# A change to a kernel

A Trainium2 kernel in Tile for eight cores. Each change is traced through the code before it is run; then its result is given, and at the end why.

## The inputs

From the reference program:

~~~python
kernel_name = 'mk_prb_d1_jaxref_r4_2d5e0e'
~~~

The reference program's inputs, by name, type and shape, before any split over the cores:

~~~text
L0_attn_x: bfloat16 [2, 2048, 512]
L0_attn_Wq: bfloat16 [16, 32, 32]
L0_attn_Wdkv: bfloat16 [16, 128, 32]
L0_attn_Wuk: bfloat16 [16, 128, 32]
L0_attn_Wuv: bfloat16 [16, 128, 32]
L0_attn_ln_g: bfloat16 [16, 128]
L0_attn_ln_b: bfloat16 [16, 128]
L0_attn_Wo_h: bfloat16 [16, 32, 32]
L0_attn_Wo: bfloat16 [512, 512]
L0_attn_bo: bfloat16 [512]
L0_ffn_gate_w: bfloat16 [512, 8]
L0_ffn_gate_b: bfloat16 [8]
L0_ffn_expert_w: bfloat16 [8, 512, 512]
L0_ffn_expert_b: bfloat16 [8, 512]
~~~

## The kernel

This version passes the check below.

~~~python
import math
import concourse.bass as bass
from concourse import mybir
F32 = mybir.dt.float32
BF = mybir.dt.bfloat16
AF = mybir.ActivationFunctionType
ALU = mybir.AluOpType
AX = mybir.AxisListType
ET = mybir.EngineType
RG = [list(range(8))]
EPS = 1e-5
NB = 15
I32 = mybir.dt.uint32
def input_shard_spec():
    hd = ("core_a", "core_b")
    return {
        "L0_attn_x": ("hbm", None, None),
        "L0_attn_Wq": (hd, None, None),
        "L0_attn_Wdkv": (hd, None, None),
        "L0_attn_Wuk": (hd, None, None),
        "L0_attn_Wuv": (hd, None, None),
        "L0_attn_ln_g": (hd, None),
        "L0_attn_ln_b": (hd, None),
        "L0_attn_Wo_h": (hd, None, None),
    }
def kernel(tc, ins, outs):
    from contextlib import ExitStack
    with ExitStack() as ctx:
        _body(ctx, tc, ins, outs)
def _body(ctx, tc, ins, outs):
    nc = tc.nc
    x = ins["L0_attn_x"]
    out = outs[0]
    const = ctx.enter_context(tc.sbuf_pool(name="const", bufs=1))
    work = ctx.enter_context(tc.sbuf_pool(name="work", bufs=3))
    pp = ctx.enter_context(tc.sbuf_pool(name="pp", bufs=8))
    ps_sc = ctx.enter_context(tc.psum_pool(name="ps_sc", bufs=3))
    ps_acc = ctx.enter_context(tc.psum_pool(name="ps_acc", bufs=1))
    ps_f = ctx.enter_context(tc.psum_pool(name="ps_f", bufs=1))
    xb = [const.tile([128, 4, 512], BF, name=f"xb{c}") for c in range(4)]
    def load_xb(c, eng=None, n0=0, n1=4):
        (eng or nc.sync).dma_start(
            out=xb[c][:, n0:n1, :],
            in_=x[0, 512 * c + 128 * n0 : 512 * c + 128 * n1, :].rearrange("(n p) d -> p n d", p=128),
        )
    def wload(name, pat, shape, eng=None):
        t = const.tile(shape, BF, name=name)
        (eng or nc.sync).dma_start(out=t[:], in_=pat)
        return t
    load_xb(0, nc.sync, 0, 2)
    pid = nc.partition_id()
    bsel = pid % 2
    gsel = pid // 2
    xo_all = const.tile([128, 4, 512], BF, name="xo_all")
    nc.scalar.dma_start(
        out=xo_all[:].rearrange("p c (o d) -> p c o d", o=1),
        in_=x[0, :, :].rearrange("(c g p) d -> p c g d", c=4, p=128)[:, :, bass.ds(gsel, 1), :],
    )
    nc.scalar.preload_act_table_set("natural_log_exp_and_others")
    wd = wload("wd", ins["L0_attn_Wdkv"][:, :, :].rearrange("h l d -> l h d"), [128, 4, 32])
    g4 = wload("g4", ins["L0_attn_ln_g"][:, :], [4, 128])
    load_xb(0, nc.sync, 2, 4)
    wuk = wload("wuk", ins["L0_attn_Wuk"][:, :, :].rearrange("h l d -> l h d"), [128, 4, 32])
    wq = wload("wq", ins["L0_attn_Wq"][:, :, :].rearrange("h i j -> (h i) j"), [128, 32])
    wuv = wload("wuv", ins["L0_attn_Wuv"][:, :, :].rearrange("h l d -> l h d"), [128, 4, 32])
    woh = wload("woh", ins["L0_attn_Wo_h"][:, :, :].rearrange("h i j -> (h i) j"), [128, 32])
    b4 = wload("b4", ins["L0_attn_ln_b"][:, :], [4, 128])
    load_xb(1)
    bo = wload("bo", ins["L0_attn_bo"][:].partition_broadcast(128), [128, 512])
    gw = wload("gw", ins["L0_ffn_gate_w"][:, :].rearrange("(k p) e -> p k e", p=128), [128, 4, 8])
    gb = wload("gb", ins["L0_ffn_gate_b"][:].partition_broadcast(128), [128, 8])
    ew = ins["L0_ffn_expert_w"]
    eb_in = ins["L0_ffn_expert_b"]
    wo = wload("wo", ins["L0_attn_Wo"][:, :].rearrange("(n p) f -> p n f", p=128), [128, 4, 512])
    wst = ctx.enter_context(tc.sbuf_pool(name="wst", bufs=4))
    dram = ctx.enter_context(tc.tile_pool(name="dram", bufs=1, space=bass.MemoryType.DRAM))
    XN = dram.tile([512, 512], BF, name="XN")
    Y = dram.tile([128 * NB, 512], BF, name="Y")
    def bulk_loads():
        gate = const.tile([128, 24], F32, name="bulk_gate")
        nc.sync.dma_start(out=gate[:], in_=mr[:].rearrange("p n k -> p (n k)"))
        load_xb(2)
        load_xb(3)
    ctx.enter_context(tc.manual_schedule(engines={ET.PE, ET.Activation, ET.DVE, ET.Pool, ET.SP}))
    ident = const.tile([128, 128], BF, name="ident")
    nc.gpsimd.memset(ident[:], 0.0)
    nc.gpsimd.affine_select(
        out=ident[:], in_=ident[:], compare_op=ALU.not_equal, fill=1.0, base=0,
        pattern=[[-1, 128]], channel_multiplier=1,
    )
    epst = const.tile([128, 1], F32, name="epst")
    nc.vector.memset(epst[:], EPS)
    bm = const.tile([128, 128], BF, name="bm")
    nc.vector.memset(bm[:], 0.0)
    bm4 = const.tile([128, 4], BF, name="bm4")
    nc.vector.memset(bm4[:], 0.0)
    for h in range(4):
        nc.vector.memset(bm[32 * h : 32 * h + 32, 32 * h : 32 * h + 32], 1.0)
        nc.vector.memset(bm4[32 * h : 32 * h + 32, h : h + 1], 1.0)
    ones = const.tile([128, 128], BF, name="ones")
    nc.vector.memset(ones[:], 1.0)
    cen = const.tile([128, 128], BF, name="cen")
    nc.vector.tensor_scalar(cen[:], ident[:], 1.0, -1.0 / 128, ALU.mult, ALU.add)
    rev8 = const.tile([128, 8], F32, name="rev8")
    thr = const.tile([128, 4], F32, name="thr")
    blkid = const.tile([128, NB], F32, name="blkid")
    io128 = const.tile([128, 128], F32, name="io128")
    pcol = const.tile([128, 1], F32, name="pcol")
    ccol = const.tile([128, 8], F32, name="ccol")
    lowe = const.tile([128, 8, 8], F32, name="lowe")
    tri = const.tile([128, 128], BF, name="tri")
    def routing_consts():
        def io(t, pattern, base=0, cm=0):
            nc.gpsimd.iota(t, pattern, base=base, channel_multiplier=cm, allow_small_or_imprecise_dtypes=True)
        io(rev8[:], [[-1, 8]], base=8)
        io(thr[:], [[128, 4]])
        io(blkid[:], [[1, NB]])
        io(io128[:], [[1, 128]])
        io(pcol[:], [[0, 1]], cm=1)
        io(ccol[:].rearrange("p (k c) -> p k c", k=2), [[0, 2], [1, 4]])
        io(lowe[:], [[1, 8], [-1, 8]])
        nc.gpsimd.tensor_scalar(lowe[:], lowe[:], 0.0, None, ALU.is_gt)
        nc.gpsimd.affine_select(
            out=tri[:], in_=ones[:], compare_op=ALU.is_gt, fill=0.0, base=0, pattern=[[1, 128]],
            channel_multiplier=-1,
        )
    xnT = const.tile([128, 2048], BF, name="xnT")
    kT = const.tile([128, 2048], BF, name="kT")
    qT = const.tile([128, 2048], BF, name="qT")
    V = const.tile([128, 16, 4, 33], BF, name="V")
    mv = const.tile([128, 4, 2], F32, name="mv")
    rr = const.tile([128, 4], F32, name="rr")
    rl = const.tile([128, 4], F32, name="rl")
    mvo = const.tile([128, 3, 2], F32, name="mvo")
    rlo = const.tile([128, 3], F32, name="rlo")
    mro = const.tile([128, 3, 2], F32, name="mro")
    mo4 = const.tile([128, 4, 2], F32, name="mo4")
    mre = const.tile([128, 8, 6], F32, name="mre")
    mr = const.tile([128, 12, 2], F32, name="mr")
    xn = const.tile([128, 16, 128], BF, name="xn")
    kk = const.tile([128, 16, 4, 32], BF, name="kk")
    pr = const.tile([128, 2048], BF, name="pr")
    snd = [const.tile([128, 8, 128], BF, name=f"snd{e}") for e in range(4)]
    rcv = [const.tile([128, 8, 128], BF, name=f"rcv{e}") for e in range(4)]
    res = [const.tile([128, 512], BF, name=f"res{e}") for e in range(4)]
    evp = ctx.enter_context(tc.sbuf_pool(name="evp", bufs=2))
    evr = {}
    def scratch():
        return ps_sc.tile([128, 2, 512], F32, name="sc", tag="sc")
    def sF():
        return ps_f.tile([128, 512], F32, name="ft", tag="ft")[:]
    def sA():
        return ps_acc.tile([128, 512], F32, name="acc", tag="acc")[:]
    def sS():
        return scratch()[:, 0, :]
    def st_stats(n):
        st = work.tile([128, 6], F32, name="st")
        nc.vector.bn_stats(st[:], xb[n // 4][:, n % 4, :])
        nc.vector.bn_aggr(mv[:, n, :], st[:])
    def st_rsq(n0, n1):
        nc.scalar.activation(rl[:, n0:n1], mv[:, n0:n1, 1], AF.Ln, bias=epst[:])
        nc.scalar.activation(rr[:, n0:n1], rl[:, n0:n1], AF.Exp, scale=-0.5)
    def so_stats(c):
        st = work.tile([128, 6], F32, name="st")
        nc.vector.bn_stats(st[:], xo_all[:, c, :])
        nc.vector.bn_aggr(mvo[:, c - 1, :], st[:])
    def so_rsq():
        nc.vector.tensor_copy(mro[:, :, 0], mvo[:, :, 0])
        nc.scalar.activation(rlo[:], mvo[:, :, 1], AF.Ln, bias=epst[:])
        nc.scalar.activation(mro[:, :, 1], rlo[:], AF.Exp, scale=-0.5)
    def so_gather():
        with tc.collective(replica_groups=RG, shared_outs=[mre[:]], sems=1) as cc:
            (sem,) = cc.sems
            inc = cc.remote_dma_broadcast_einops(
                mre[:], mro[:].rearrange("p c k -> p (c k)"), remote_sem=sem, repeat="R p f -> S p R f"
            )
            cc.wait_inc(sem, inc, acquire=[mre[:]])
    def so_pick():
        nc.vector.tensor_copy(
            mr[:].rearrange("p (c g) k -> p g c k", c=3),
            mre[:].rearrange("p (g b) (c k) -> p g b c k", b=2, c=3)[:, :, bass.ds(bsel, 1), :, :].rearrange(
                "p g b c k -> p g (b c) k"
            ),
        )
    def st_xn(n0, n1, eng=None):
        for n in range(n0, n1):
            m_, r_ = (mv[:, n, 0:1], rr[:, n : n + 1]) if n < 4 else (mr[:, n - 4, 0:1], mr[:, n - 4, 1:2])
            (eng or nc.vector).tensor_scalar(
                xn[:, n, :], xb[n // 4][:, n % 4, bass.ds(gsel * 128, 128)], m_, r_,
                ALU.subtract, ALU.mult,
            )
    def st_B(n0, n1, bank, cp=None):
        t = bank.bitcast(BF)
        for n in range(n0, n1):
            nc.tensor.transpose(t[:, 128 * (n - n0) : 128 * (n - n0) + 128], xn[:, n, :], ident[:])
        return lambda: (cp or nc.vector.tensor_copy)(xnT[:, 128 * n0 : 128 * n1], t[:, 0 : 128 * (n1 - n0)])
    def st_C1(n0, n1, bank):
        cs = slice(128 * n0, 128 * n1)
        t = bank[:, 0 : 128 * (n1 - n0)]
        nc.tensor.matmul(t, Gb[:], xnT[:, cs], start=True, stop=True)
        return lambda: nc.vector.tensor_tensor(pr[:, cs], t, xnT[:, cs], ALU.mult)
    def st_C2(n0, n1, bank, cp=None):
        cs = slice(128 * n0, 128 * n1)
        t = bank[:, 0 : 128 * (n1 - n0)]
        nc.tensor.matmul(t, Qb[:], xnT[:, cs], start=True, stop=True)
        return lambda: (cp or nc.vector.tensor_copy)(qT[:, cs], t)
    vcs = {}
    def st_D(n0, n1, bank):
        m = 4 * (n1 - n0)
        for n in range(n0, n1):
            nc.tensor.matmul(
                bank[:, 4 * (n - n0) : 4 * (n - n0) + 4], pr[:, 128 * n : 128 * n + 128], bm4[:],
                start=True, stop=True,
            )
        def post():
            vc = work.tile([128, 16], F32, name="vc")
            nc.vector.tensor_scalar(vc[:, 0:m], bank[:, 0:m], 0.0, EPS, ALU.max, ALU.add)
            vcs[n0] = vc
        return post
    rks = {}
    def st_rk(n0, n1):
        m = 4 * (n1 - n0)
        vl = work.tile([128, 16], F32, name="vl")
        rk = work.tile([128, 16], F32, name="rk")
        nc.scalar.activation(vl[:, 0:m], vcs[n0][:, 0:m], AF.Ln)
        nc.scalar.activation(rk[:, 0:m], vl[:, 0:m], AF.Exp, scale=-0.5)
        rks[n0] = rk
    def st_kk(n0, n1, eng):
        m = 4 * (n1 - n0)
        eng.tensor_tensor(
            kk[:, n0:n1, :, :].rearrange("p n h d -> p (n h) d"),
            xn[:, n0:n1, :].rearrange("p n (h d) -> p (n h) d", h=4),
            rks[n0][:, 0:m].unsqueeze(2).broadcast_to([128, m, 32]), ALU.mult,
        )
    def st_E(n0, n1, bank, cp=None):
        t = bank.bitcast(BF)
        for n in range(n0, n1):
            nc.tensor.transpose(
                t[:, 128 * (n - n0) : 128 * (n - n0) + 128],
                kk[:, n, :, :].rearrange("p h d -> p (h d)"), ident[:],
            )
        return lambda: (cp or nc.vector.tensor_copy)(kT[:, 128 * n0 : 128 * n1], t[:, 0 : 128 * (n1 - n0)])
    def st_F(n0, n1, bank, cp=None):
        m = n1 - n0
        for n in range(n0, n1):
            nc.tensor.matmul(
                bank[:, 128 * (n - n0) : 128 * (n - n0) + 128], kT[:, 128 * n : 128 * n + 128], Nb[:],
                start=True, stop=True,
            )
        return lambda: (cp or nc.vector.tensor_copy)(
            V[:, n0:n1, :, 0:32], bank[:, 0 : 128 * m].rearrange("p (n h e) -> p n h e", n=m, h=4)
        )
    def scores(u, j, sa, sb):
        for i in range(2):
            kt = 2 * j + i
            q0 = 256 * u + (128 if (j == u and i == 1) else 0)
            n = 256 * (u + 1) - q0
            for h in range(4):
                hs = slice(32 * h, 32 * h + 32)
                nc.tensor.matmul(
                    (sa, sb)[h // 2][:, h % 2, 256 * i : 256 * i + n],
                    kT[hs, 128 * kt : 128 * kt + 128], qT[hs, q0 : q0 + n],
                    start=True, stop=True, tile_position=(32 * h, 0),
                )
    def exps(u, j, sa, sb, mid=None):
        W = 512 if j < u else 384
        P = []
        for s_ in (sa, sb):
            if mid and s_ is sb:
                mid()
            t = pp.tile([128, 2, 512], BF, name="P", tag="P")
            nc.scalar.activation(t[:, :, 0:W], s_[:, :, 0:W], AF.Exp)
            P.append(t)
        if j == u:
            for t in P:
                v = t[:].rearrange("p h (i c) -> p h i c", i=2)[:, :, :, 0:128]
                nc.gpsimd.affine_select(
                    out=v, in_=v, pattern=[[0, 2], [0, 2], [1, 128]], compare_op=ALU.is_ge, fill=0.0,
                    base=0, channel_multiplier=-1,
                )
        return P
    groups = [(u, j) for u in range(8) for j in [u] + list(range(u))]
    G = len(groups)
    SA = {}
    SB = {}
    P = {}
    fbase = const.tile([128, 4, 512], F32, name="fbase")
    xnr = const.tile([128, 4, 512], BF, name="xnr")
    xoT = const.tile([128, 4, 512], BF, name="xoT")
    S8 = const.tile([128, 8], F32, name="S8")
    lg = const.tile([128, 4, 8], F32, name="lg")
    oh = const.tile([128, 2, 4, 8], F32, name="oh")
    Mb = const.tile([128, 4, 8], BF, name="Mb")
    Mc = const.tile([128, 5, 8], BF, name="Mc")
    slot = const.tile([128, 8], F32, name="slot")
    slot_i = const.tile([128, 8], I32, name="slot_i")
    tok_i = const.tile([128, NB], I32, name="tok_i")
    eb_i = const.tile([128, NB], mybir.dt.int32, name="eb_i")
    rh = const.tile([128, 8, 2, NB], BF, name="rh")
    ohl = const.tile([128, 8, 128], BF, name="ohl")
    def own_stats():
        nc.vector.tensor_copy(mo4[:, 0, 0:1], mv[:, :, 0][:, bass.ds(gsel, 1)])
        nc.vector.tensor_copy(mo4[:, 0, 1:2], rr[:, bass.ds(gsel, 1)])
        nc.vector.tensor_copy(mo4[:, 1:4, :], mro[:])
    def own_base(c):
        nc.gpsimd.tensor_tensor(fbase[:, c, :], xo_all[:, c, :], bo[:], ALU.add)
    def own_norm(c):
        nc.vector.tensor_scalar(
            xnr[:, c, :], xo_all[:, c, :], mo4[:, c, 0:1], mo4[:, c, 1:2], ALU.subtract, ALU.mult
        )
    def own_store():
        nc.sync.dma_start(out=XN[:, :].rearrange("(c p) d -> p c d", p=128), in_=xnr[:])
    def own_T(c, bank, cp=None):
        t = bank.bitcast(BF)
        for k in range(4):
            nc.tensor.transpose(t[:, 128 * k : 128 * k + 128], xo_all[:, c, 128 * k : 128 * k + 128], ident[:])
        return lambda: (cp or nc.vector.tensor_copy)(xoT[:, c, :], t[:, 0:512])
    def gate_mm(bank):
        for k in range(4):
            nc.tensor.matmul(bank[:, 32:40], ones[:], gw[:, k, :], start=(k == 0), stop=(k == 3))
        for c in range(4):
            for k in range(4):
                nc.tensor.matmul(
                    bank[:, 8 * c : 8 * c + 8], xoT[:, c, 128 * k : 128 * k + 128], gw[:, k, :],
                    start=(k == 0), stop=(k == 3),
                )
        def post():
            tt = nc.vector.tensor_tensor
            mu = mo4[:, :, 0:1].broadcast_to([128, 4, 8])
            nc.vector.tensor_copy(S8[:], bank[:, 32:40])
            t0 = work.tile([128, 4, 8], F32, name="rt0")
            tt(t0[:], S8[:].unsqueeze(1).broadcast_to([128, 4, 8]), mu, ALU.mult)
            tt(lg[:], bank[:, 0:32].rearrange("p (c e) -> p c e", c=4), t0[:], ALU.subtract)
        return post
    def bcl(ap, n):
        return ap.unsqueeze(2).broadcast_to([ap.shape[0], ap.shape[1], n])
    rev_b = rev8[:].unsqueeze(1).broadcast_to([128, 4, 8])
    def route_top(k):
        tt = nc.vector.tensor_tensor
        if k == 0:
            tt(lg[:], lg[:], mo4[:, :, 1:2].broadcast_to([128, 4, 8]), ALU.mult)
            tt(lg[:], lg[:], gb[:].unsqueeze(1).broadcast_to([128, 4, 8]), ALU.add)
        else:
            nc.vector.scalar_tensor_tensor(lg[:], oh[:, 0], -1e30, lg[:], ALU.mult, ALU.add)
        m = work.tile([128, 4], F32, name="rm")
        nc.vector.reduce_max(m[:], lg[:], axis=AX.X)
        q = work.tile([128, 4, 8], F32, name="rq")
        tt(q[:], lg[:], bcl(m[:], 8), ALU.is_equal)
        tt(q[:], q[:], rev_b, ALU.mult)
        i_ = work.tile([128, 4], F32, name="ri")
        nc.vector.reduce_max(i_[:], q[:], axis=AX.X)
        tt(oh[:, k], rev_b, bcl(i_[:], 8), ALU.is_equal)
        if k == 1:
            tt(Mb[:], oh[:, 0], oh[:, 1], ALU.add)
            nc.vector.memset(Mc[:, 0, :], 0.0)
            for c in range(4):
                tt(Mc[:, c + 1, :], Mc[:, c, :], Mb[:, c, :], ALU.add)
    def rank_mm(bank):
        R = bank[:, 0:32]
        nc.tensor.matmul(R, tri[:], Mb[:].rearrange("p c e -> p (c e)"), start=True, stop=False)
        nc.tensor.matmul(R, ones[:], Mc[:, 0:4, :].rearrange("p c e -> p (c e)"), start=False, stop=True)
        nc.tensor.matmul(bank[:, 32:40], ones[:], Mc[:, 4, :], start=True, stop=True)
        def post():
            tt = nc.vector.tensor_tensor
            q = work.tile([128, 8, 4], F32, name="rc")
            tt(q[:], bcl(bank[:, 32:40], 4), thr[:].unsqueeze(1).broadcast_to([128, 8, 4]), ALU.is_gt)
            nb = work.tile([128, 8], F32, name="rnb")
            nc.vector.reduce_sum(nb[:], q[:], axis=AX.X)
            up = work.tile([128, 8, 8], F32, name="rup")
            tt(up[:], lowe[:], nb[:].unsqueeze(1).broadcast_to([128, 8, 8]), ALU.mult)
            cx = work.tile([128, 8], F32, name="rcx")
            nc.vector.reduce_sum(cx[:], up[:], axis=AX.X)
            sf = work.tile([128, 4, 8], F32, name="rsf")
            nc.vector.scalar_tensor_tensor(
                sf[:], cx[:].unsqueeze(1).broadcast_to([128, 4, 8]), 128.0, R.rearrange("p (c e) -> p c e", c=4),
                ALU.mult, ALU.add,
            )
            for k in range(2):
                t = work.tile([128, 4, 8], F32, name="rst")
                tt(t[:], oh[:, k], sf[:], ALU.mult)
                nc.vector.reduce_sum(slot[:, 4 * k : 4 * k + 4], t[:], axis=AX.X)
            tt(nb[:], nb[:], cx[:], ALU.add)
            eq = work.tile([128, NB, 8], F32, name="req")
            tt(eq[:], bcl(blkid[:], 8), nb[:].unsqueeze(1).broadcast_to([128, NB, 8]), ALU.is_ge)
            ebf = work.tile([128, NB], F32, name="rebf")
            nc.vector.reduce_sum(ebf[:], eq[:], axis=AX.X)
            nc.vector.tensor_scalar(eb_i[:], ebf[:], 7.0, None, ALU.min)
            nc.vector.tensor_copy(slot_i[:], slot[:])
        return post
    def route_inv():
        tt = nc.vector.tensor_tensor
        hi_i = work.tile([128, 8], I32, name="rhi")
        nc.vector.tensor_scalar(hi_i[:], slot_i[:], 7, None, ALU.logical_shift_right)
        hi = work.tile([128, 8], F32, name="rhf")
        nc.vector.tensor_copy(hi[:], hi_i[:])
        lo = work.tile([128, 8], F32, name="rlo_")
        nc.vector.scalar_tensor_tensor(lo[:], hi[:], -128.0, slot[:], ALU.mult, ALU.add)
        tt(ohl[:], bcl(lo[:], 128), io128[:].unsqueeze(1).broadcast_to([128, 8, 128]), ALU.is_equal)
        oq = work.tile([128, 8, NB], F32, name="roq")
        tt(oq[:], bcl(hi[:], NB), blkid[:].unsqueeze(1).broadcast_to([128, 8, NB]), ALU.is_equal)
        nc.vector.tensor_scalar(rh[:, :, 0, :], oq[:], pcol[:], None, ALU.mult)
        tt(rh[:, :, 1, :], oq[:], bcl(ccol[:], NB), ALU.mult)
    def inv_mm(bank):
        for k in range(8):
            nc.tensor.matmul(
                bank[:, 0 : 2 * NB], ohl[:, k, :], rh[:, k, :, :].rearrange("p a b -> p (a b)"),
                start=(k == 0), stop=(k == 7),
            )
        def post():
            t1 = work.tile([128, NB], F32, name="rt1")
            nc.vector.tensor_copy(t1[:], bank[:, 0:NB])
            nc.vector.scalar_tensor_tensor(tok_i[:], bank[:, NB : 2 * NB], 128.0, t1[:], ALU.mult, ALU.add)
        return post
    we, be, xg, xgT, ft = {}, {}, {}, {}, {}
    def blk_load(i):
        e_ = nc.sync.value_load(eb_i[0:1, i : i + 1], min_val=0, max_val=7)
        we[i] = wst.tile([128, 4, 512], BF, name="we", tag="we")
        nc.sync.dma_start(
            out=we[i][:].rearrange("p (x k) o -> p x k o", x=1),
            in_=ew[bass.ds(e_, 1), :, :].rearrange("e (k p) o -> p e k o", p=128),
        )
        be[i] = wst.tile([128, 512], BF, name="be", tag="be")
        nc.sync.dma_start(
            out=be[i][:], in_=eb_in[bass.ds(e_, 1), :].rearrange("e o -> (e o)").partition_broadcast(128)
        )
    def blk_gather(i):
        xg[i] = wst.tile([128, 512], BF, name="xg", tag="xg")
        nc.gpsimd.indirect_dma_start(
            xg[i][:], None, XN[:, :], bass.IndirectOffsetOnAxis(ap=tok_i[:, i : i + 1], axis=0)
        )
    def blk_T(i, bank):
        t = bank.bitcast(BF)
        for k in range(4):
            nc.tensor.transpose(t[:, 128 * k : 128 * k + 128], xg[i][:, 128 * k : 128 * k + 128], ident[:])
        xgT[i] = wst.tile([128, 512], BF, name="xgT", tag="xgT")
        return lambda: nc.vector.tensor_copy(xgT[i][:], t[:, 0:512])
    def blk_mm(i):
        ft[i] = sF()
        for k in range(4):
            nc.tensor.matmul(
                ft[i], xgT[i][:, 128 * k : 128 * k + 128], we[i][:, k, :], start=(k == 0), stop=(k == 3)
            )
    def blk_post(i):
        z = work.tile([128, 512], BF, name="z")
        nc.vector.tensor_tensor(z[:], ft.pop(i), be[i][:], ALU.add)
        y = work.tile([128, 512], BF, name="y")
        nc.vector.tensor_scalar(y[:], z[:], 0.0, None, ALU.max)
        nc.sync.dma_start(out=Y[128 * i : 128 * i + 128, :], in_=y[:])
    yg = const.tile([128, 8, 512], BF, name="yg")
    def comb_gather(c):
        for k in range(2):
            nc.gpsimd.indirect_dma_start(
                yg[:, 4 * k + c, :], None, Y[:, :], bass.IndirectOffsetOnAxis(ap=slot_i[:, 4 * k + c : 4 * k + c + 1], axis=0)
            )
    def comb_add(c):
        t = work.tile([128, 512], F32, name="ysum")
        nc.vector.tensor_tensor(t[:], yg[:, c, :], yg[:, 4 + c, :], ALU.add)
        nc.vector.scalar_tensor_tensor(fbase[:, c, :], t[:], 0.5, fbase[:, c, :], ALU.mult, ALU.add)
    woT = const.tile([128, 4, 512], BF, name="woT")
    def prep_wo(k, bank):
        t = bank.bitcast(BF)
        for n in range(4):
            nc.tensor.transpose(t[:, 128 * n : 128 * n + 128], wo[:, n, 128 * k : 128 * k + 128], ident[:])
        return lambda: nc.vector.tensor_copy(woT[:, k, :], t[:, 0:512])
    def pv(u, j, P_, acc, first):
        for i in range(2):
            kt = 2 * j + i
            for h in range(4):
                for qb in range(2):
                    if j == u and i == 1:
                        if qb == 0:
                            continue
                        c0 = 256
                    else:
                        c0 = 256 * i + 128 * qb
                    nc.tensor.matmul(
                        acc[:, qb, h, :], P_[h // 2][:, h % 2, c0 : c0 + 128], V[:, kt, h, :],
                        start=(first and i == 0 and h == 0 and qb == 0), stop=(j == u - 1 or u == 0),
                        skip_group_check=True,
                    )
    fo = {}
    def finish_dve(u, acc):
        rd = work.tile([128, 8], F32, name="rd")
        av = acc.rearrange("p b h e -> p (b h) e")
        nc.vector.reciprocal(rd[:], av[:, :, 32])
        o = work.tile([128, 8, 32], BF, name="o")
        nc.vector.tensor_tensor(
            o[:], av[:, :, 0:32], rd[:].unsqueeze(2).broadcast_to([128, 8, 32]), ALU.mult
        )
        fo[u] = o
    def finish_T(u, bank):
        t = bank.bitcast(BF)
        of = fo[u][:].rearrange("p (b h) e -> p b (h e)", b=2)
        for b in range(2):
            nc.tensor.transpose(t[:, 128 * b : 128 * b + 128], of[:, b, :], ident[:])
        h = 2 * (u % 2)
        return lambda: nc.vector.tensor_scalar(
            snd[u // 2][:].rearrange("p (g b) q -> p g b q", b=2)[:, h : h + 2, bass.ds(bsel, 1), :],
            t[:, 0:256].rearrange("p (g b q) -> p g b q", g=2, b=1),
            cvT[:], None, ALU.add,
        )
    def exchange(e):
        with tc.collective(replica_groups=RG, shared_outs=[rcv[e][:]], sems=1) as cc:
            (sem,) = cc.sems
            inc = cc.remote_dma_broadcast_einops(
                rcv[e][:], snd[e][:].rearrange("p s q -> p (s q)"), remote_sem=sem,
                rearrange="R p (S q) -> S p R q",
            )
            cc.wait_inc(sem, inc, acquire=[rcv[e][:]])
    def outproj(e, bank):
        rv = rcv[e][:].rearrange("p (g b) q -> p g b q", b=2)
        for g in range(4):
            nc.tensor.matmul(
                bank, rv[:, g, bass.ds(bsel, 1), :].rearrange("p b q -> p (b q)"), woT[:, g, :],
                start=(g == 0), stop=(g == 3),
            )
        return lambda: nc.vector.tensor_tensor(res[e][:], bank, fbase[:, e, :], ALU.add)
    def gather(e):
        evr[e] = evp.tile([128, 8, 512], BF, name="evr", tag="evr")
        with tc.collective(replica_groups=RG, shared_outs=[evr[e][:]], sems=1) as cc:
            (sem,) = cc.sems
            inc = cc.remote_dma_broadcast_einops(
                evr[e][:], res[e][:], remote_sem=sem, repeat="R p f -> S p R f"
            )
            cc.wait_inc(sem, inc, acquire=[evr[e][:]])
        for b in range(2):
            nc.sync.dma_start(
                out=out[b, 512 * e : 512 * e + 512, :].rearrange("(g q) d -> q g d", q=128),
                in_=evr[e][:].rearrange("p (g b) d -> p g b d", b=2)[:, :, b, :],
            )
    nc.gpsimd.memset(V[:, :, :, 32:33], 1.0)
    for e in range(4):
        nc.gpsimd.memset(snd[e][:], 0.0)
    st_stats(0)
    st_stats(1)
    st_rsq(0, 2)
    p = sF()
    nc.tensor.matmul(p[:, 0:128], cen[:], wd[:].rearrange("p h d -> p (h d)"), start=True, stop=True)
    wc = const.tile([128, 128], BF, name="wc")
    nc.scalar.copy(wc[:], p[:, 0:128])
    p2 = sA()
    nc.tensor.matmul(p2[:, 0:4], g4[:], ident[0:4, 0:4], start=True, stop=True)
    gbT = const.tile([128, 8], BF, name="gbT")
    nc.scalar.copy(gbT[:, 0:4], p2[:, 0:4])
    st_xn(0, 2)
    def masked(bank, lhsT, rhs, name, scale=1.0):
        nc.tensor.matmul(bank[:, 0:128], lhsT, rhs, start=True, stop=True)
        t = const.tile([128, 128], BF, name=name)
        nc.vector.scalar_tensor_tensor(t[:], bank[:, 0:128], scale, bm[:], ALU.mult, ALU.mult)
        return t
    def blk(src, name):
        t = const.tile([128, 4, 32], BF, name=name)
        nc.gpsimd.tensor_tensor(
            t[:], src[:].unsqueeze(1).broadcast_to([128, 4, 32]),
            bm[:].rearrange("p (h d) -> p h d", h=4), ALU.mult,
        )
        return t[:].rearrange("p h d -> p (h d)")
    def transp(bank, src, name):
        qb = bank.bitcast(BF)
        nc.tensor.transpose(qb[:, 0:128], src, ident[:])
        t = const.tile([128, 128], BF, name=name)
        nc.scalar.copy(t[:], qb[:, 0:128])
        return t
    wq_b = blk(wq, "wq_b")
    woh_b = blk(woh, "woh_b")
    Gb = masked(sS(), wc[:], wc[:], "Gb", 1.0 / 128)
    b = st_B(0, 2, sS(), nc.scalar.copy)
    wcg = const.tile([128, 4, 32], BF, name="wcg")
    nc.vector.tensor_tensor(
        wcg[:], wc[:].rearrange("p (h d) -> p h d", h=4),
        gbT[:, 0:4].unsqueeze(2).broadcast_to([128, 4, 32]), ALU.mult,
    )
    wcgf = wcg[:].rearrange("p h d -> p (h d)")
    b()
    st_stats(2)
    wqT = transp(sS(), wq_b, "wqT")
    T1 = masked(sA(), wuk[:].rearrange("p h d -> p (h d)"), wcgf, "T1")
    b = st_C1(0, 2, sF())
    b()
    st_stats(3)
    q = sS()
    nc.tensor.matmul(q[:, 0:128], wqT[:], T1[:], start=True, stop=True)
    Qb = const.tile([128, 128], BF, name="Qb")
    nc.scalar.mul(Qb[:], q[:, 0:128], 1.0 / math.sqrt(128.0))
    b = st_D(0, 2, sS())
    b()
    st_rk(0, 2)
    b = st_C2(0, 2, sS(), nc.scalar.copy)
    b()
    st_rsq(2, 4)
    so_stats(1)
    st_kk(0, 2, nc.vector)
    b = st_E(0, 2, sF())
    st_xn(2, 4)
    b()
    so_stats(2)
    SA[0] = scratch()
    SB[0] = scratch()
    scores(*groups[0], SA[0], SB[0])
    so_stats(3)
    def mid0():
        so_rsq()
        so_gather()
    P[0] = exps(*groups[0], SA[0], SB[0], mid0)
    b = st_B(2, 4, sA())
    b()
    T2 = masked(sF(), wuv[:].rearrange("p h d -> p (h d)"), wcgf, "T2")
    b = st_C1(2, 4, sS())
    b()
    b = st_C2(2, 4, sA())
    b()
    b = st_D(2, 4, sF())
    b()
    st_rk(2, 4)
    wohT = transp(sS(), woh_b, "wohT")
    own_stats()
    st_kk(2, 4, nc.vector)
    b = st_E(2, 4, sA())
    b()
    so_pick()
    bulk_loads()
    st_xn(4, 8)
    q = sF()
    nc.tensor.matmul(q[:, 0:128], T2[:], wohT[:], start=True, stop=True)
    nc.tensor.matmul(q[:, 128:132], b4[:], ident[0:4, 0:4], start=True, stop=True)
    Nb = const.tile([128, 128], BF, name="Nb")
    nc.vector.tensor_copy(Nb[:], q[:, 0:128])
    nc.vector.tensor_copy(gbT[:, 4:8], q[:, 128:132])
    cvT = const.tile([128, 1], F32, name="cvT")
    bwb = const.tile([128, 1], BF, name="bwb")
    def bias_col1(bank):
        nc.tensor.matmul(bank[:, 0:4], wuv[:].rearrange("p h d -> p (h d)"), gbT[:, 4:8], start=True, stop=True)
        def post():
            bws = const.tile([128, 4], F32, name="bws")
            nc.vector.tensor_tensor(bws[:], bank[:, 0:4], bm4[:], ALU.mult)
            bw1 = const.tile([128, 1], F32, name="bw1")
            nc.vector.reduce_sum(bw1[:], bws[:], axis=AX.X)
            nc.vector.tensor_copy(bwb[:], bw1[:])
        return post
    def bias_col2(bank):
        nc.tensor.matmul(bank[:, 0:1], wohT[:], bwb[:], start=True, stop=True)
        return lambda: nc.vector.tensor_copy(cvT[:], bank[:, 0:1])
    ex = {g: [] for g in range(G + 2)}
    pre = {g: [] for g in range(G + 2)}
    dv = {g: [] for g in range(G + 2)}
    ac = {g: [] for g in range(G + 2)}
    po = {g: [] for g in range(G + 2)}
    rx = {g: [] for g in range(G)}
    ap_ = {g: [] for g in range(G + 2)}
    rx[0] += [lambda k: st_B(4, 8, k), lambda k: st_F(0, 4, k)]
    pre[0] += [routing_consts]
    ex[0] += [lambda k: st_C1(4, 8, k), lambda k: st_C2(4, 8, k)]
    rx[1] += [lambda k: st_E(4, 8, k), bias_col1]
    ap_[1] += [lambda: st_rk(4, 8)]
    pre[1] += [lambda: st_kk(4, 8, nc.vector)]
    ex[1] += [lambda k: own_T(0, k), lambda k: own_T(1, k)]
    ex[2] += [lambda k: own_T(2, k)]
    rx[2] += [bias_col2, lambda k: st_F(4, 8, k), lambda k: own_T(3, k)]
    rx[3] += [gate_mm]
    dv[2] += [lambda: own_norm(0), lambda: own_norm(1), lambda: own_norm(2), lambda: own_norm(3), own_store]
    dv[3] += [lambda: route_top(0), lambda: route_top(1)]
    ex[4] += [rank_mm]
    dv[4] += [route_inv, lambda: st_xn(8, 12)]
    rx[5] += [inv_mm]
    ex[5] += [lambda k: st_B(8, 12, k)]
    ex[6] += [lambda k: st_C1(8, 12, k), lambda k: st_C2(8, 12, k)]
    ex[7] += [lambda k: st_D(8, 12, k)]
    ap_[8] += [lambda: st_rk(8, 12)]
    pre[8] += [lambda: st_kk(8, 12, nc.vector)]
    ex[8] += [lambda k: st_E(8, 12, k)]
    ex[9] += [lambda k: st_F(8, 12, k)]
    for k_ in range(4):
        ex[(3, 26, 27, 27)[k_]] += [lambda k, k_=k_: prep_wo(k_, k)]
    dv[12] += [lambda: st_xn(12, 14)]
    dv[13] += [lambda: st_xn(14, 16)]
    ex[14] += [lambda k: st_B(12, 16, k)]
    ex[15] += [lambda k: st_C1(12, 16, k)]
    ex[17] += [lambda k: st_C2(12, 16, k)]
    ex[18] += [lambda k: st_D(12, 16, k)]
    ap_[19] += [lambda: st_rk(12, 16)]
    pre[19] += [lambda: st_kk(12, 16, nc.vector)]
    ex[19] += [lambda k: st_E(12, 16, k)]
    ex[20] += [lambda k: st_F(12, 16, k)]
    for c in range(4):
        pre[10 + c] += [lambda c=c: own_base(c)]
    fblk = {11 + i: i for i in range(NB)}
    for g, i in fblk.items():
        po[g - 4] += [lambda i=i: blk_load(i), lambda i=i: blk_gather(i)]
        ex[g - 1] += [lambda k, i=i: blk_T(i, k)]
    po[26] += [lambda: comb_gather(0), lambda: comb_gather(1)]
    po[27] += [lambda: comb_gather(2), lambda: comb_gather(3)]
    dv[28] += [lambda: comb_add(0)]
    dv[29] += [lambda: comb_add(1)]
    dv[30] += [lambda: comb_add(2)]
    dv[31] += [lambda: comb_add(3)]
    ends = {}
    for g, (u, j) in enumerate(groups):
        ends[u] = g
    for u in range(7):
        ex[ends[u] + 2] = [lambda k, u=u: finish_T(u, k)] + ex[ends[u] + 2]
        if u % 2 == 1:
            po[ends[u] + 2] += [lambda u=u: exchange(u // 2)]
    for e, s_ in ((0, 29), (1, 31), (2, 33)):
        ex[s_] += [lambda k, e=e: outproj(e, k)]
        po[s_] += [lambda e=e: gather(e)]
    acc = {}
    def do_pv(g):
        u, j = groups[g]
        first = j == u
        if first:
            acc[u] = sA()[:, 0:264].rearrange("p (b h e) -> p b h e", b=2, h=4)
        pv(u, j, P.pop(g), acc[u], first)
        if g == ends[u]:
            finish_dve(u, acc[u])
    def extras(g, x_):
        assert len(ex[g]) <= 2 or g + 2 >= G, (g, len(ex[g]))
        posts = [f(x_[:, i, :]) for i, f in enumerate(ex[g])]
        for f in posts:
            f()
    def rounds(fs):
        for f in fs:
            f(sF())()
    SA[1] = scratch()
    for g in range(G):
        if g + 1 < G:
            SB[g + 1] = scratch()
            scores(*groups[g + 1], SA[g + 1], SB[g + 1])
            for f in ap_[g]:
                f()
            P[g + 1] = exps(*groups[g + 1], SA[g + 1], SB[g + 1])
        for f in pre[g]:
            f()
        rounds(rx[g])
        if g >= 1:
            do_pv(g - 1)
        if g + 2 < G:
            SA[g + 2] = scratch()
        if ex[g]:
            extras(g, SA[g + 2] if g + 2 < G else scratch())
        if g == 0:
            rounds([lambda k: st_D(4, 8, k)])
        if g in fblk:
            blk_mm(fblk[g])
            blk_post(fblk[g])
        for f in dv[g] + ac[g] + po[g]:
            f()
    do_pv(G - 1)
    x_ = scratch()
    finish_T(7, x_[:, 0, :])()
    exchange(3)
    x_ = scratch()
    outproj(3, x_[:, 0, :])()
    gather(3)
~~~

## The check

Each version is built for the chip and then run in the instruction-level simulator with its race detector on. The run must end, and the outputs must be finite and agree with the reference within bounds. A version can fail by a data race, a semaphore race, a deadlock, NaN or inf, wrong values, a read of memory that it has not written, or a refusal by the build. The simulator fills memory that was never written with NaN and refuses most reads of bytes that still belong to an earlier tile. Tile gives a tile its slot at its first write; tiles of one tag take their slots in the order in which the code first writes them, while other ready work may be reordered; a deadlock over slots is found when the kernel is built.

## Change 1, to the kernel above

~~~diff
--- before.py
+++ after.py
@@ -52,20 +52,20 @@
     bsel = pid % 2
     gsel = pid // 2
     xo_all = const.tile([128, 4, 512], BF, name="xo_all")
-    nc.scalar.dma_start(
-        out=xo_all[:].rearrange("p c (o d) -> p c o d", o=1),
-        in_=x[0, :, :].rearrange("(c g p) d -> p c g d", c=4, p=128)[:, :, bass.ds(gsel, 1), :],
-    )
     nc.scalar.preload_act_table_set("natural_log_exp_and_others")
     wd = wload("wd", ins["L0_attn_Wdkv"][:, :, :].rearrange("h l d -> l h d"), [128, 4, 32])
     g4 = wload("g4", ins["L0_attn_ln_g"][:, :], [4, 128])
     load_xb(0, nc.sync, 2, 4)
     wuk = wload("wuk", ins["L0_attn_Wuk"][:, :, :].rearrange("h l d -> l h d"), [128, 4, 32])
     wq = wload("wq", ins["L0_attn_Wq"][:, :, :].rearrange("h i j -> (h i) j"), [128, 32])
+    load_xb(1)
     wuv = wload("wuv", ins["L0_attn_Wuv"][:, :, :].rearrange("h l d -> l h d"), [128, 4, 32])
     woh = wload("woh", ins["L0_attn_Wo_h"][:, :, :].rearrange("h i j -> (h i) j"), [128, 32])
+    nc.sync.dma_start(
+        out=xo_all[:].rearrange("p c (o d) -> p c o d", o=1),
+        in_=x[0, :, :].rearrange("(c g p) d -> p c g d", c=4, p=128)[:, :, bass.ds(gsel, 1), :],
+    )
     b4 = wload("b4", ins["L0_attn_ln_b"][:, :], [4, 128])
-    load_xb(1)
     bo = wload("bo", ins["L0_attn_bo"][:].partition_broadcast(128), [128, 512])
     gw = wload("gw", ins["L0_ffn_gate_w"][:, :].rearrange("(k p) e -> p k e", p=128), [128, 4, 8])
     gb = wload("gb", ins["L0_ffn_gate_b"][:].partition_broadcast(128), [128, 8])
@@ -77,7 +77,7 @@
     XN = dram.tile([512, 512], BF, name="XN")
     Y = dram.tile([128 * NB, 512], BF, name="Y")
     def bulk_loads():
-        gate = const.tile([128, 24], F32, name="bulk_gate")
+        gate = const.tile([128, 16], F32, name="bulk_gate")
         nc.sync.dma_start(out=gate[:], in_=mr[:].rearrange("p n k -> p (n k)"))
         load_xb(2)
         load_xb(3)
@@ -104,7 +104,7 @@
     rev8 = const.tile([128, 8], F32, name="rev8")
     thr = const.tile([128, 4], F32, name="thr")
     blkid = const.tile([128, NB], F32, name="blkid")
-    io128 = const.tile([128, 128], F32, name="io128")
+    io128 = const.tile([128, 128], BF, name="io128")
     pcol = const.tile([128, 1], F32, name="pcol")
     ccol = const.tile([128, 8], F32, name="ccol")
     lowe = const.tile([128, 8, 8], F32, name="lowe")
@@ -128,15 +128,15 @@
     kT = const.tile([128, 2048], BF, name="kT")
     qT = const.tile([128, 2048], BF, name="qT")
     V = const.tile([128, 16, 4, 33], BF, name="V")
-    mv = const.tile([128, 4, 2], F32, name="mv")
-    rr = const.tile([128, 4], F32, name="rr")
-    rl = const.tile([128, 4], F32, name="rl")
-    mvo = const.tile([128, 3, 2], F32, name="mvo")
-    rlo = const.tile([128, 3], F32, name="rlo")
-    mro = const.tile([128, 3, 2], F32, name="mro")
+    mv = const.tile([128, 8, 2], F32, name="mv")
+    rr = const.tile([128, 8], F32, name="rr")
+    rl = const.tile([128, 8], F32, name="rl")
+    mvo = const.tile([128, 2, 2], F32, name="mvo")
+    rlo = const.tile([128, 2], F32, name="rlo")
+    mro = const.tile([128, 2, 2], F32, name="mro")
     mo4 = const.tile([128, 4, 2], F32, name="mo4")
-    mre = const.tile([128, 8, 6], F32, name="mre")
-    mr = const.tile([128, 12, 2], F32, name="mr")
+    mre = const.tile([128, 8, 4], F32, name="mre")
+    mr = const.tile([128, 8, 2], F32, name="mr")
     xn = const.tile([128, 16, 128], BF, name="xn")
     kk = const.tile([128, 16, 4, 32], BF, name="kk")
     pr = const.tile([128, 2048], BF, name="pr")
@@ -163,7 +163,7 @@
     def so_stats(c):
         st = work.tile([128, 6], F32, name="st")
         nc.vector.bn_stats(st[:], xo_all[:, c, :])
-        nc.vector.bn_aggr(mvo[:, c - 1, :], st[:])
+        nc.vector.bn_aggr(mvo[:, c - 2, :], st[:])
     def so_rsq():
         nc.vector.tensor_copy(mro[:, :, 0], mvo[:, :, 0])
         nc.scalar.activation(rlo[:], mvo[:, :, 1], AF.Ln, bias=epst[:])
@@ -177,14 +177,14 @@
             cc.wait_inc(sem, inc, acquire=[mre[:]])
     def so_pick():
         nc.vector.tensor_copy(
-            mr[:].rearrange("p (c g) k -> p g c k", c=3),
-            mre[:].rearrange("p (g b) (c k) -> p g b c k", b=2, c=3)[:, :, bass.ds(bsel, 1), :, :].rearrange(
+            mr[:].rearrange("p (c g) k -> p g c k", c=2),
+            mre[:].rearrange("p (g b) (c k) -> p g b c k", b=2, c=2)[:, :, bass.ds(bsel, 1), :, :].rearrange(
                 "p g b c k -> p g (b c) k"
             ),
         )
     def st_xn(n0, n1, eng=None):
         for n in range(n0, n1):
-            m_, r_ = (mv[:, n, 0:1], rr[:, n : n + 1]) if n < 4 else (mr[:, n - 4, 0:1], mr[:, n - 4, 1:2])
+            m_, r_ = (mv[:, n, 0:1], rr[:, n : n + 1]) if n < 8 else (mr[:, n - 8, 0:1], mr[:, n - 8, 1:2])
             (eng or nc.vector).tensor_scalar(
                 xn[:, n, :], xb[n // 4][:, n % 4, bass.ds(gsel * 128, 128)], m_, r_,
                 ALU.subtract, ALU.mult,
@@ -299,9 +299,13 @@
     rh = const.tile([128, 8, 2, NB], BF, name="rh")
     ohl = const.tile([128, 8, 128], BF, name="ohl")
     def own_stats():
-        nc.vector.tensor_copy(mo4[:, 0, 0:1], mv[:, :, 0][:, bass.ds(gsel, 1)])
-        nc.vector.tensor_copy(mo4[:, 0, 1:2], rr[:, bass.ds(gsel, 1)])
-        nc.vector.tensor_copy(mo4[:, 1:4, :], mro[:])
+        nc.vector.tensor_copy(
+            mo4[:, 0:2, 0:1], mv[:, :, 0].rearrange("p (c g) -> p c g", c=2)[:, :, bass.ds(gsel, 1)]
+        )
+        nc.vector.tensor_copy(
+            mo4[:, 0:2, 1:2], rr[:].rearrange("p (c g) -> p c g", c=2)[:, :, bass.ds(gsel, 1)]
+        )
+        nc.vector.tensor_copy(mo4[:, 2:4, :], mro[:])
     def own_base(c):
         nc.gpsimd.tensor_tensor(fbase[:, c, :], xo_all[:, c, :], bo[:], ALU.add)
     def own_norm(c):
@@ -335,6 +339,10 @@
     def bcl(ap, n):
         return ap.unsqueeze(2).broadcast_to([ap.shape[0], ap.shape[1], n])
     rev_b = rev8[:].unsqueeze(1).broadcast_to([128, 4, 8])
+    def max8(dst, src):
+        nc.vector.reduce_max(dst, src, axis=AX.X)
+    def sum8(dst, src):
+        nc.vector.reduce_sum(dst, src, axis=AX.X)
     def route_top(k):
         tt = nc.vector.tensor_tensor
         if k == 0:
@@ -343,12 +351,12 @@
         else:
             nc.vector.scalar_tensor_tensor(lg[:], oh[:, 0], -1e30, lg[:], ALU.mult, ALU.add)
         m = work.tile([128, 4], F32, name="rm")
-        nc.vector.reduce_max(m[:], lg[:], axis=AX.X)
+        max8(m[:], lg[:])
         q = work.tile([128, 4, 8], F32, name="rq")
         tt(q[:], lg[:], bcl(m[:], 8), ALU.is_equal)
         tt(q[:], q[:], rev_b, ALU.mult)
         i_ = work.tile([128, 4], F32, name="ri")
-        nc.vector.reduce_max(i_[:], q[:], axis=AX.X)
+        max8(i_[:], q[:])
         tt(oh[:, k], rev_b, bcl(i_[:], 8), ALU.is_equal)
         if k == 1:
             tt(Mb[:], oh[:, 0], oh[:, 1], ALU.add)
@@ -360,42 +368,47 @@
         nc.tensor.matmul(R, tri[:], Mb[:].rearrange("p c e -> p (c e)"), start=True, stop=False)
         nc.tensor.matmul(R, ones[:], Mc[:, 0:4, :].rearrange("p c e -> p (c e)"), start=False, stop=True)
         nc.tensor.matmul(bank[:, 32:40], ones[:], Mc[:, 4, :], start=True, stop=True)
-        def post():
-            tt = nc.vector.tensor_tensor
-            q = work.tile([128, 8, 4], F32, name="rc")
-            tt(q[:], bcl(bank[:, 32:40], 4), thr[:].unsqueeze(1).broadcast_to([128, 8, 4]), ALU.is_gt)
-            nb = work.tile([128, 8], F32, name="rnb")
-            nc.vector.reduce_sum(nb[:], q[:], axis=AX.X)
-            up = work.tile([128, 8, 8], F32, name="rup")
-            tt(up[:], lowe[:], nb[:].unsqueeze(1).broadcast_to([128, 8, 8]), ALU.mult)
-            cx = work.tile([128, 8], F32, name="rcx")
-            nc.vector.reduce_sum(cx[:], up[:], axis=AX.X)
-            sf = work.tile([128, 4, 8], F32, name="rsf")
-            nc.vector.scalar_tensor_tensor(
-                sf[:], cx[:].unsqueeze(1).broadcast_to([128, 4, 8]), 128.0, R.rearrange("p (c e) -> p c e", c=4),
-                ALU.mult, ALU.add,
-            )
-            for k in range(2):
-                t = work.tile([128, 4, 8], F32, name="rst")
-                tt(t[:], oh[:, k], sf[:], ALU.mult)
-                nc.vector.reduce_sum(slot[:, 4 * k : 4 * k + 4], t[:], axis=AX.X)
-            tt(nb[:], nb[:], cx[:], ALU.add)
-            eq = work.tile([128, NB, 8], F32, name="req")
-            tt(eq[:], bcl(blkid[:], 8), nb[:].unsqueeze(1).broadcast_to([128, NB, 8]), ALU.is_ge)
-            ebf = work.tile([128, NB], F32, name="rebf")
-            nc.vector.reduce_sum(ebf[:], eq[:], axis=AX.X)
-            nc.vector.tensor_scalar(eb_i[:], ebf[:], 7.0, None, ALU.min)
-            nc.vector.tensor_copy(slot_i[:], slot[:])
-        return post
+        return lambda: nc.vector.tensor_copy(RN[:], bank[:, 0:40])
+    RN = const.tile([128, 40], F32, name="RN")
+    hi = const.tile([128, 8], F32, name="rhf")
+    nb = const.tile([128, 8], F32, name="rnb")
+    cx = const.tile([128, 8], F32, name="rcx")
+    lo = const.tile([128, 8], BF, name="rlo_")
+    def route_slots():
+        tt = nc.vector.tensor_tensor
+        R = RN[:, 0:32].rearrange("p (c e) -> p c e", c=4)
+        q = work.tile([128, 8, 4], F32, name="rc")
+        tt(q[:], bcl(RN[:, 32:40], 4), thr[:].unsqueeze(1).broadcast_to([128, 8, 4]), ALU.is_gt)
+        sum8(nb[:], q[:])
+        up = work.tile([128, 8, 8], F32, name="rup")
+        tt(up[:], lowe[:], nb[:].unsqueeze(1).broadcast_to([128, 8, 8]), ALU.mult)
+        sum8(cx[:], up[:])
+        cx128 = work.tile([128, 8], F32, name="rcx128")
+        nc.vector.tensor_scalar(cx128[:], cx[:], 128.0, None, ALU.mult)
+        sf = work.tile([128, 4, 8], F32, name="rsf")
+        tt(sf[:], cx128[:].unsqueeze(1).broadcast_to([128, 4, 8]), R, ALU.add)
+        t = work.tile([128, 8, 8], F32, name="rst")
+        for k in range(2):
+            tt(t[:, 4 * k : 4 * k + 4, :], oh[:, k], sf[:], ALU.mult)
+        sum8(slot[:], t[:])
+    def route_slots2():
+        tt = nc.vector.tensor_tensor
+        nc.vector.tensor_copy(slot_i[:], slot[:])
+        hi_i = work.tile([128, 8], I32, name="rhi")
+        nc.vector.tensor_scalar(hi_i[:], slot_i[:], 7, None, ALU.logical_shift_right)
+        nc.vector.tensor_copy(hi[:], hi_i[:])
+        nc.vector.scalar_tensor_tensor(lo[:], hi[:], -128.0, slot[:], ALU.mult, ALU.add)
+        tt(nb[:], nb[:], cx[:], ALU.add)
+        eq = work.tile([128, NB, 8], F32, name="req")
+        tt(eq[:], bcl(blkid[:], 8), nb[:].unsqueeze(1).broadcast_to([128, NB, 8]), ALU.is_ge)
+        ebf = work.tile([128, NB], F32, name="rebf")
+        sum8(ebf[:], eq[:])
+        nc.vector.tensor_scalar(eb_i[:], ebf[:], 7.0, None, ALU.min)
     def route_inv():
         tt = nc.vector.tensor_tensor
-        hi_i = work.tile([128, 8], I32, name="rhi")
-        nc.vector.tensor_scalar(hi_i[:], slot_i[:], 7, None, ALU.logical_shift_right)
-        hi = work.tile([128, 8], F32, name="rhf")
-        nc.vector.tensor_copy(hi[:], hi_i[:])
-        lo = work.tile([128, 8], F32, name="rlo_")
-        nc.vector.scalar_tensor_tensor(lo[:], hi[:], -128.0, slot[:], ALU.mult, ALU.add)
-        tt(ohl[:], bcl(lo[:], 128), io128[:].unsqueeze(1).broadcast_to([128, 8, 128]), ALU.is_equal)
+        nc.vector.tensor_tensor(
+            ohl[:], bcl(lo[:], 128), io128[:].unsqueeze(1).broadcast_to([128, 8, 128]), ALU.is_equal
+        )
         oq = work.tile([128, 8, NB], F32, name="roq")
         tt(oq[:], bcl(hi[:], NB), blkid[:].unsqueeze(1).broadcast_to([128, 8, NB]), ALU.is_equal)
         nc.vector.tensor_scalar(rh[:, :, 0, :], oq[:], pcol[:], None, ALU.mult)
@@ -577,55 +590,51 @@
     T1 = masked(sA(), wuk[:].rearrange("p h d -> p (h d)"), wcgf, "T1")
     b = st_C1(0, 2, sF())
     b()
-    st_stats(3)
     q = sS()
     nc.tensor.matmul(q[:, 0:128], wqT[:], T1[:], start=True, stop=True)
     Qb = const.tile([128, 128], BF, name="Qb")
     nc.scalar.mul(Qb[:], q[:, 0:128], 1.0 / math.sqrt(128.0))
     b = st_D(0, 2, sS())
+    st_stats(3)
     b()
     st_rk(0, 2)
     b = st_C2(0, 2, sS(), nc.scalar.copy)
     b()
     st_rsq(2, 4)
-    so_stats(1)
     st_kk(0, 2, nc.vector)
     b = st_E(0, 2, sF())
     st_xn(2, 4)
     b()
-    so_stats(2)
+    st_stats(4)
     SA[0] = scratch()
     SB[0] = scratch()
     scores(*groups[0], SA[0], SB[0])
-    so_stats(3)
-    def mid0():
-        so_rsq()
-        so_gather()
-    P[0] = exps(*groups[0], SA[0], SB[0], mid0)
-    b = st_B(2, 4, sA())
-    b()
-    T2 = masked(sF(), wuv[:].rearrange("p h d -> p (h d)"), wcgf, "T2")
+    b = st_B(2, 4, sA(), nc.scalar.copy)
+    b()
+    P[0] = exps(*groups[0], SA[0], SB[0])
+    st_stats(5)
     b = st_C1(2, 4, sS())
     b()
-    b = st_C2(2, 4, sA())
-    b()
+    b2 = st_C2(2, 4, sA())
+    b2()
     b = st_D(2, 4, sF())
+    st_stats(6)
     b()
     st_rk(2, 4)
-    wohT = transp(sS(), woh_b, "wohT")
-    own_stats()
+    T2 = masked(sS(), wuv[:].rearrange("p h d -> p (h d)"), wcgf, "T2")
+    wohT = transp(sF(), woh_b, "wohT")
+    st_stats(7)
     st_kk(2, 4, nc.vector)
+    st_rsq(4, 8)
     b = st_E(2, 4, sA())
-    b()
-    so_pick()
-    bulk_loads()
     st_xn(4, 8)
+    b()
     q = sF()
     nc.tensor.matmul(q[:, 0:128], T2[:], wohT[:], start=True, stop=True)
     nc.tensor.matmul(q[:, 128:132], b4[:], ident[0:4, 0:4], start=True, stop=True)
     Nb = const.tile([128, 128], BF, name="Nb")
-    nc.vector.tensor_copy(Nb[:], q[:, 0:128])
-    nc.vector.tensor_copy(gbT[:, 4:8], q[:, 128:132])
+    nc.scalar.copy(Nb[:], q[:, 0:128])
+    nc.scalar.copy(gbT[:, 4:8], q[:, 128:132])
     cvT = const.tile([128, 1], F32, name="cvT")
     bwb = const.tile([128, 1], BF, name="bwb")
     def bias_col1(bank):
@@ -647,23 +656,32 @@
     po = {g: [] for g in range(G + 2)}
     rx = {g: [] for g in range(G)}
     ap_ = {g: [] for g in range(G + 2)}
-    rx[0] += [lambda k: st_B(4, 8, k), lambda k: st_F(0, 4, k)]
-    pre[0] += [routing_consts]
+    rx[0] += [lambda k: st_B(4, 8, k), lambda k: st_F(0, 4, k, nc.scalar.copy)]
+    pre[0] += [routing_consts, lambda: so_stats(2)]
     ex[0] += [lambda k: st_C1(4, 8, k), lambda k: st_C2(4, 8, k)]
+    ap_[1] += [lambda: st_rk(4, 8)]
+    pre[1] += [lambda: so_stats(3), lambda: st_kk(4, 8, nc.vector)]
     rx[1] += [lambda k: st_E(4, 8, k), bias_col1]
-    ap_[1] += [lambda: st_rk(4, 8)]
-    pre[1] += [lambda: st_kk(4, 8, nc.vector)]
-    ex[1] += [lambda k: own_T(0, k), lambda k: own_T(1, k)]
-    ex[2] += [lambda k: own_T(2, k)]
-    rx[2] += [bias_col2, lambda k: st_F(4, 8, k), lambda k: own_T(3, k)]
-    rx[3] += [gate_mm]
-    dv[2] += [lambda: own_norm(0), lambda: own_norm(1), lambda: own_norm(2), lambda: own_norm(3), own_store]
-    dv[3] += [lambda: route_top(0), lambda: route_top(1)]
-    ex[4] += [rank_mm]
-    dv[4] += [route_inv, lambda: st_xn(8, 12)]
-    rx[5] += [inv_mm]
+    ac[1] += [so_rsq, own_stats]
+    rx[2] += [bias_col2, lambda k: st_F(4, 8, k)]
+    po[1] += [so_gather]
+    ex[2] += [lambda k: own_T(0, k, nc.scalar.copy)]
+    rx[3] += [lambda k: own_T(1, k), lambda k: own_T(2, k), lambda k: own_T(3, k)]
+    rx[4] += [gate_mm]
+    pre[3] += [so_pick, bulk_loads]
+    dv[2] += [lambda: own_norm(0), lambda: own_norm(1)]
+    dv[3] += [lambda: own_norm(2), lambda: own_norm(3), own_store]
+    dv[4] += [lambda: route_top(0)]
+    dv[5] += [lambda: route_top(1)]
+    rx[6] += [rank_mm]
+    dv[6] += [route_slots]
+    dv[7] += [route_slots2]
+    dv[8] += [route_inv]
+    rx[9] += [inv_mm]
+    dv[4] += [lambda: st_xn(8, 12)]
     ex[5] += [lambda k: st_B(8, 12, k)]
-    ex[6] += [lambda k: st_C1(8, 12, k), lambda k: st_C2(8, 12, k)]
+    rx[6] += [lambda k: st_C1(8, 12, k)]
+    ex[6] += [lambda k: st_C2(8, 12, k)]
     ex[7] += [lambda k: st_D(8, 12, k)]
     ap_[8] += [lambda: st_rk(8, 12)]
     pre[8] += [lambda: st_kk(8, 12, nc.vector)]
@@ -685,7 +703,8 @@
         pre[10 + c] += [lambda c=c: own_base(c)]
     fblk = {11 + i: i for i in range(NB)}
     for g, i in fblk.items():
-        po[g - 4] += [lambda i=i: blk_load(i), lambda i=i: blk_gather(i)]
+        po[g - 4] += [lambda i=i: blk_load(i)]
+        po[g - 2] += [lambda i=i: blk_gather(i)]
         ex[g - 1] += [lambda k, i=i: blk_T(i, k)]
     po[26] += [lambda: comb_gather(0), lambda: comb_gather(1)]
     po[27] += [lambda: comb_gather(2), lambda: comb_gather(3)]
~~~

### Trace

1. The hunks, in order.
 - The `xo_all` load moves from the scalar queue to the sync queue. `load_xb(1)` moves ahead of `wuv`.
 - `bulk_gate` becomes [128,16]. `io128` becomes BF.
 - `mv`, `rr`, `rl` cover 8 tiles. `mvo`, `rlo`, `mro` cover 2 chunks. `mre` is [128,8,4] and `mr` is [128,8,2].
 - `so_stats` uses index `c - 2`, `so_pick` uses c=2, and `st_xn` switches at n=8.
 - `own_stats` fills `mo4[:, 0:2]` locally and `mo4[:, 2:4]` from `mro`.
 - `max8`/`sum8` wrap the reductions. The `rank_mm` post copies to `RN`. `route_slots`, `route_slots2` and a shorter `route_inv` use const `hi`, `nb`, `cx`, `lo`.
 - The preamble is reordered, touching tags sc, ft, acc. Some copies go to ScalarE.
 - The loop tables are rescheduled, and `blk_gather` moves to g-2.

2. Load of `xo_all`. The destination and source patterns are unchanged; the issuing queue differs, and the load now stands after `woh`. Is `gsel` usable on sync? `pid = nc.partition_id()` names no engine, and its derivatives already index on scalar (the old load), vector (`st_xn`) and tensor (`outproj`). A value restricted to one engine would not serve those. How sync gets it is builder behaviour, not printed; a small residue. First readers are `so_stats(2)` in `pre[0]` and `own_T(0)`, both tracked reads of a tile that is fully written.

3. Shapes of the statistics. `mr` flattened is 8*2 = 16 floats, equal to `gate` [128,16]. `mro` flattened is 4, and `mre[128,8,4]` takes 8 ranks times 4. In `so_pick`, the view `(g b) (c k)` has g=4, b=2, c=2, k=2. After the b pick, the shape is p,4,2,2, the same as `mr` viewed as `p g c k`. `mr` index is 4c+g. Tile n=8 reads `mr[:, 0]`: c=0, g=0. c=0 holds `so_stats(2)`, so chunk 2, tiles 8..11. n=15 reads index 7: c=1, g=3, chunk 3. Correct, and in bounds.

4. `own_stats`: `mv[:, :, 0]` is [128,8], viewed (c g) with c=2, picked to [128,2,1]; destination `mo4[:, 0:2, 0:1]` is [128,2,1]. Element 4c+gsel is the tile that `xo_all[:, c]` holds. `rr` is handled alike. Who writes them? `st_stats(0..7)` all run in the preamble, `st_rsq(0,2)`, `(2,4)` and `(4,8)` fill `rr`. `mro` comes from `so_rsq`, which reads both columns of `mvo`: `so_stats(2)` in `pre[0]`, `so_stats(3)` in `pre[1]`. `ac[1] += [so_rsq, own_stats]` comes later than both. Every byte has its writer before the read.

5. Is `st_rsq(4, 8)` before `st_xn(4, 8)`, and after `st_stats(7)`? The text has `st_stats(7)`, `st_kk`, `st_rsq(4, 8)`, `st_E`, `st_xn(4, 8)`. Yes. `xb[1]` is loaded ahead of the manual schedule.

6. PSUM slots in the preamble. sc has 3 slots, ft and acc one each. `SA[0]`, `SB[0]` are written by `scores`. Then `st_B(2,4,sA(), nc.scalar.copy)` precedes `exps`: PE transposes need `xn` 2,3 from DVE, issued before; ScalarE's copy then precedes its exps, and no PE work it needs waits for those exps. C1(2,4) takes the third sc slot. C2(2,4) on acc needs the B copy, already queued. D(2,4) uses ft; its post is queued on DVE before `wohT` writes ft. T2 on sc waits for `exps(0)` or earlier reads. E(2,4) on acc waits for the `b2()` read. `q = sF()` waits for the `wohT` scalar copy. On DVE `st_xn(4,8)` sits between E and its copy, but needs only `rr` from ScalarE, whose order is st_rk(2,4), wohT copy, st_rsq; the `wohT` transpose precedes st_E on PE. No cycle forms.

7. ScalarE operands: `st_F(0,4,k,nc.scalar.copy)` reads fp32 PSUM and writes bf16 SBUF with a partition dim and three free dims; V is [n,h,e] strided 132,33,1. Legal for ScalarE, which reads PSUM. `own_T(0, k, nc.scalar.copy)` reads bf16 PSUM; the PSUM page of the Trainium skill allows reads of any dtype at element alignment. Transposes of 128 columns have even runs.

8. Loop, first trips. g=0: `scores` for (1,1) needs kT and qT tiles 2,3, ready. B(4,8), F(0,4) rounds on ft; `Nb` is written. C1, C2(4,8) in `ex[0]`, D(4,8) at the end. g=1: scores (1,0), `st_rk(4,8)` reads `vcs[4]`, `st_kk`, E(4,8), `bias_col1`. g=2: `scores` (2,2) needs kT tiles 4,5 and qT from 512: present. `bias_col2` in `rx[2]` writes `cvT` before `finish_T(0)` in `ex[2]`. F(4,8) in `rx[2]` precedes `do_pv(3)` at g=4.

9. `so_gather` at `po[1]`. Could its wait block something that feeds it? The input is `mro`, written by DVE and ScalarE in `ac[1]`, after the exps of group 2, (1,0), which has no Pool mask. Group 1's mask was queued on Pool earlier. Every core issues the same sequence, and `exchange(0)` follows at `po[4]`. The reader `so_pick` in `pre[3]` comes after `acquire=[mre[:]]`. Then `bulk_loads` follows on sync, and `own_store` in `dv[3]` is behind it. `st_xn(8,12)` in `dv[4]` is after both xb[2] and mr. No loop.

10. Extras limit of two. ends are 0,2,5,9,14,20,27. ex[2]: finish_T(0) and own_T(0), 2. ex[4]: 1. ex[6]: C2, 1. ex[7]: finish_T(2) and D(8,12), 2. ex[11]: finish_T(3), blk_T(1), 2. ex[14]: B(12,16), blk_T(4), 2. The assert holds.

11. Routing order. own_T(0) in ex[2], 1..3 in rx[3], `gate_mm` in rx[4]: `xoT` is complete. `route_top(0)` is in dv[4], `(1)` in dv[5], `rank_mm` in rx[6]. `RN` is created after the def but before any call. Its copy covers columns 0:40, exactly R plus the counts. The R group closes before the 32:40 start, so the bank-wide clearing of written-bits loses nothing.

12. Arithmetic. `cx128` is a separate tile, so `cx` stays in blocks for `tt(nb, nb, cx)`. `t[:, 4k:4k+4]` summed gives `slot[4k+c]`, as before. `lo` is at most 127 and `io128` at most 127, both exact in BF; the iota carries `allow_small_or_imprecise_dtypes=True`. `hi`, `lo` are written in dv[7] and read in dv[8].

13. Block timing. `blk_load(0)` is in po[7]; `eb_i` comes in dv[7], and the list is `dv[g] + ac[g] + po[g]`. `inv_mm` in rx[9] writes `tok_i`; `blk_gather(0)` is in po[9]; `blk_T(0)` in ex[10]; `blk_mm(0)` at g=11. Last: i=14, g=25, load po[21], gather po[23], transpose ex[24]. At po[11], we(4) reuses slot 0 after `blk_mm(0)` at g=11, queued before po. `be` likewise follows `blk_post(0)`. `slot_i` is ready long before `comb_gather` in po[26].

14. K path for chunk 2: B ex[5], C1 rx[6], C2 ex[6], D ex[7], rk and kk at 8, E ex[8]; scores for group 10, (4,4), run at g=9. In time. `xnT` is read by C1 one trip after B's copy.

15. Weighing: no fault was found. The riskiest new access is the late `mr` path, closed by `pre[3] += [so_pick, bulk_loads]` after `po[1]` and before `dv[4]`. The residue is the `gsel` offset on sync and the BF iota. A pass is forecast.

Verdict before the run: it passes the check (chance of passing: 87 in 100).

### Result

The version passed the check.

## Why change 1 passed

A near version read memory that it had not written, or went out of bounds:

~~~text
concourse.bass_interp.WorkerFailure: Worker process crashed during simulation: 2 (exit code 1), 3 (exit code 1), 4 (exit code 1), 6 (exit code 1), 7 (exit code 1)
Worker 2 raised RuntimeError: Attempt to read data for sbuf tensor tok_i_232 (id: 74) accessed memory that's uninitialized
(The other workers' errors are in this exception's `raised`, and on stderr.)
~~~

From that version to this one:

~~~diff
--- before.py
+++ after.py
@@ -704,5 +704,6 @@
     fblk = {11 + i: i for i in range(NB)}
     for g, i in fblk.items():
-        po[g - 4] += [lambda i=i: blk_load(i), lambda i=i: blk_gather(i)]
+        po[g - 4] += [lambda i=i: blk_load(i)]
+        po[g - 2] += [lambda i=i: blk_gather(i)]
         ex[g - 1] += [lambda k, i=i: blk_T(i, k)]
     po[26] += [lambda: comb_gather(0), lambda: comb_gather(1)]
~~~

The near version broke at the inverse routing table. Change 1 moves its writer from `rx[5] += [inv_mm]` to `rx[9] += [inv_mm]`; the post of `inv_mm` is the only writer of `tok_i`. Its reader is the index operand `tok_i[:, i : i + 1]` in `blk_gather`.

The near version kept both block calls in `po[g - 4]`. With `fblk = {11 + i: i for i in range(NB)}`, block 0 gathers in `po[7]` and block 1 in `po[8]`, both before `rx[9]` in program order. Tile cannot make a read wait for a write issued later, so the index tile is still unwritten. The message names exactly that: `sbuf tensor tok_i_232`, "uninitialized". It names no instruction; `blk_gather(0)` at trip 7 is the likely reader, being the first.

Here `po[g - 2] += [lambda i=i: blk_gather(i)]` puts block 0 in `po[9]`, and trip 9 runs `rounds(rx[g])` before `po[g]`. The transpose follows in `ex[10]`. `blk_load` may stay in `po[7]`, because it reads `eb_i`, written by `route_slots2` in `dv[7]`, which runs before `po[7]`. In the kernel before change 1 `po[g - 4]` was safe because `inv_mm` stood at trip 5. The rule comes from the code's order and the message.

On a chip. No chip run of this version is shown, and a pass in the simulator leaves that open.

The trace in hindsight. The forecast was right. Step 13 decided it: it sets `inv_mm` in `rx[9]` against `blk_gather(0)` in `po[9]` and `eb_i` in `dv[7]` against `po[7]`, and its last block recounts to `po[21]`, `po[23]`, `ex[24]`. Step 15 ranks the late `mr` path as riskiest, while the near run shows the `tok_i` order is where a close variant fails; that line was closed, but not singled out. Step 2 left `gsel` on the sync queue to unseen builder behaviour, and step 12 rested the bf16 iota on its flag; the pass settles both for the build and the simulator. The trace named no fault, and the run showed none.

To carry over. When a schedule table moves the writer of an index tile to a later trip, recompute the first trip of every reader from its offset formula, and check the order of the lists inside a shared trip. Check calls paired in one lambda list separately, since their operands may be ready at different trips.
